# A change to a kernel

A Trainium2 kernel in raw Bass. Each change is traced through the code before it is run; then its result is given, and at the end why.

## The inputs

From the reference program:

~~~python
kernel_name = 'mk_seq_postln_d1_jaxref_r8_bf8921'
_drawn_inputs = setup_inputs
def setup_inputs(seed: int=0):
    np.random.seed(seed)
    _w = jnp.asarray
    def _L0_attn_setup():
        import jax, jax.numpy as jnp
        import numpy as np
        DIM = 128
        HEADS = 16
        DIM_HEAD = 64
        key = jax.random.key(seed)
        ks = jax.random.split(key, 6)
        inner = HEADS * DIM_HEAD
        s = lambda fan_in: 1.0 / np.sqrt(fan_in)
        return {'x': jax.random.normal(ks[0], (4, 512, DIM), dtype=jnp.float32), 'W_qkv': jax.random.normal(ks[1], (DIM, inner * 3), dtype=jnp.float32) * s(DIM), 'W_f': jax.random.normal(ks[2], (DIM_HEAD, DIM_HEAD), dtype=jnp.float32) * s(DIM_HEAD), 'b_f': jax.random.normal(ks[3], (DIM_HEAD,), dtype=jnp.float32) * 0.01, 'W_out': jax.random.normal(ks[4], (inner, DIM), dtype=jnp.float32) * s(inner), 'b_out': jax.random.normal(ks[5], (DIM,), dtype=jnp.float32) * 0.01}
    _L0_attn_in = _L0_attn_setup()
    def _L0_ffn_setup():
        import jax, jax.numpy as jnp
        import numpy as np
        NUM_EXPERTS = 8
        TOP_K = 2
        key = jax.random.key(seed)
        ks = jax.random.split(key, 6)
        B, S, D, F = (2, 256, 128, 512)
        E = NUM_EXPERTS
        sd = 1.0 / np.sqrt(D)
        sf = 1.0 / np.sqrt(F)
        return {'x': jax.random.normal(ks[0], (B, S, D), dtype=jnp.float32), 'gate_w': jax.random.normal(ks[1], (E, D), dtype=jnp.float32) * sd, 'w1': jax.random.uniform(ks[2], (F, E, D), dtype=jnp.float32, minval=-sd, maxval=sd), 'b1': jax.random.uniform(ks[3], (E, F), dtype=jnp.float32, minval=-sd, maxval=sd), 'w2': jax.random.uniform(ks[4], (D, E, F), dtype=jnp.float32, minval=-sf, maxval=sf), 'b2': jax.random.uniform(ks[5], (E, D), dtype=jnp.float32, minval=-sf, maxval=sf)}
    _L0_ffn_in = _L0_ffn_setup()
    _d = {'L0_attn_x': _L0_attn_in['x'], 'L0_attn_W_qkv': _L0_attn_in['W_qkv'], 'L0_attn_W_f': _L0_attn_in['W_f'], 'L0_attn_b_f': _L0_attn_in['b_f'], 'L0_attn_W_out': _L0_attn_in['W_out'], 'L0_attn_b_out': _L0_attn_in['b_out'], 'L0_ffn_gate_w': _L0_ffn_in['gate_w'], 'L0_ffn_w1': _L0_ffn_in['w1'], 'L0_ffn_b1': _L0_ffn_in['b1'], 'L0_ffn_w2': _L0_ffn_in['w2'], 'L0_ffn_b2': _L0_ffn_in['b2']}
    _x0 = _d['L0_attn_x']
    _d['L0_attn_x'] = jax.random.normal(jax.random.fold_in(jax.random.key(seed), 1), (8, 512, 128), dtype=_x0.dtype)
    del _x0
    return _d
def setup_inputs(seed=0):
    import zlib
    import numpy as np
    out = dict(_drawn_inputs(seed))
    spreads = {}
    factors = {'L0_attn_b_f': 8.0, 'L0_attn_b_out': 4.464, 'L0_ffn_b1': 7.025, 'L0_ffn_b2': 4.959}
    for name, (base, spread) in spreads.items():
        noise = np.random.default_rng([zlib.crc32(name.encode()), seed]).standard_normal(out[name].shape)
        drawn = base * np.exp(spread * noise) if base else spread * noise
        out[name] = jnp.asarray(drawn.astype(out[name].dtype))
    for name, factor in factors.items():
        out[name] = (out[name] * factor).astype(out[name].dtype)
    return out
~~~

## The kernel

This version passes the check below. Parts that the changes do not touch are left out, as marked.

~~~python
from contextlib import ExitStack
import numpy as np
import concourse.bass as bass
from concourse import mybir
ALU = mybir.AluOpType
ACT = mybir.ActivationFunctionType
AX_X = mybir.AxisListType.X
F32 = mybir.dt.float32
F32R = mybir.dt.float32r
BF16 = mybir.dt.bfloat16
I32 = mybir.dt.int32
U32 = mybir.dt.uint32
ds = bass.ds
P = 128
D = 128
B, S = 8, 512
N = B * S
TILES = S // P
H, DH = 16, 64
HD = H * DH
CH = HD // P
E, F = 8, 512
FC = F // P
TOPK = 2
PIECES = TILES * TOPK
BLK = 256
NBLK = (N * TOPK + E * (BLK - 1)) // BLK
REGION = N + BLK
SAFE = 6
EARLY = -(-(SAFE * S * TOPK - E * (BLK - 1)) // BLK)
LATE = NBLK - EARLY
ERAS = (4, SAFE, B - 1, B)
def whole(batches):
    return (batches * S * TOPK + E * (BLK - 1)) // BLK
NEEDS = [max(EARLY + E, whole(4)) if g < 4 else whole(6) if g < 6 else whole(g + 1) for g in range(B)]
FETCH = {30: 0, 31: 1, 33: 2, 34: 3, 37: 4, 38: 5}
STAT_AT = {**{28 + q: (q,) for q in range(8)}, 37: (8,), 38: (9,), 39: (10,), 40: (11, 12, 13)}
CHAIN_AT = {36: (0, 4, 0), 37: (0, 4, 1), 40: (4, 7, None)}
NORM_AT = {38: 0}
PAIRED = 8
RELAYED = (3, *(2 for _ in range(1, B - 1)), CH)
COPIES = 8
HALVED = NBLK - 2
ROW = D + 4
XS_ROWS = E * REGION + BLK
NOWHERE = E * REGION
LN_EPS = 1e-5
NORM_EPS = 1e-6
RSQRT_SEED = float(0x5F3759DF)
SLOTS = 6
ROW_SLOTS = 10
KT_SLOTS = 4
W_ROW = 2 * F + FC + D
SPLIT_AT = {1: ((0, 2), (1, 5)), **{b: ((b, 3),) for b in range(2, B)}}
W_SLOTS = 8
_C = {}
_at = 0
for _name, _n in (("ident", P), ("tri", P), ("ones", P), ("mask", CH * 32), ("iota", E), ("dest", B * TILES * TOPK),
                  ("first", E), ("block", NBLK), ("step", 16), ("turn", len(ERAS) * E), ("take", 2), ("spread", HD)):
    _C[_name] = (_at, _at + _n)
    _at += _n
C_COLS = _at
QUAD = 32
def shape_constants():
    c = np.zeros((P, C_COLS), np.float32)
    def put(name, value):
        lo, hi = _C[name]
        value = np.asarray(value, np.float32).reshape(-1, hi - lo)
        c[:len(value) if len(value) > 1 else P, lo:hi] = value
    p = np.arange(P)
    put("ident", np.eye(P))
    put("tri", p[:, None] < p[None, :])
    put("ones", np.ones((P, P)))
# ... lines 74 to 87 left out
def program(nc, x, xT, wqkvT, wf, bf, wout, bout, gwT, w12, consts, out):
    ctx = ExitStack()
    with ctx:
        def sb(name, shape, dt=F32):
            return ctx.enter_context(nc.sbuf_tensor(name, shape, dt))
        def pb(name, shape, dt=F32):
            return ctx.enter_context(nc.psum_tensor(name, shape, dt))
        def sem(name):
            return ctx.enter_context(nc.semaphore(name))
        wb = nc.dram_tensor("expert_weights", [E, P, W_ROW], F32, kind="Internal").ap()
        xs = nc.dram_tensor("expert_rows", [XS_ROWS, ROW], F32, kind="Internal").ap()
        rs = nc.dram_tensor("normalisers", [CH, 2, COPIES, S], F32, kind="Internal").ap()
        ys = nc.dram_tensor("expert_results", [TOPK * N, D], F32, kind="Internal").ap()
        cst = sb("cst", [P, _C["spread"][0]])
        def con(name, rows=P):
            lo, hi = _C[name]
            return cst[0:rows, lo:hi]
# ... lines 105 to 128 left out
        gw = sb("gw", [P, E])
        turn_gate = sb("turn_gate", [P, P + E])
        ones_b = sb("ones_b", [P, P], BF16)
        tri_b = sb("tri_b", [P, P], BF16)
# ... lines 133 to 201 left out
        def copies_at(c, p):
            def tokens(q):
                return x_raw[:, q * TILES:(q + 1) * TILES, :].rearrange("p t d -> p (t d)")
            return (tokens(max(p - 1, 0)), bc[:, 0, :], bc[:, 1, :], tokens(p), gm[:, 0:S], gm[:, S:])[c - 2]
        def spread_upto(p):
            return sum(RELAYED[0:p])
        def copied_upto(p):
            return CH * p - spread_upto(p)
        def arrivals(c, p):
            return 16 * sum(c >= RELAYED[q] for q in range(p + 1))
        def bank_of(n):
            return n % 2 if n >= PAIRED else 0
        def result_at(n, t):
            return psX2[bank_of(n)][:, 0:D] if n >= HALVED and t else psY2[bank_of(n)][:, t, :]
        def before(n):
            return n if n <= PAIRED else n - 1
        in_ident, in_bf, in_c, in_fold, in_x0, in_x, in_small = (
            sem(n) for n in ("in_ident", "in_bf", "in_c", "in_fold", "in_x0", "in_x", "in_small"))
        cleared, zero_ready, filled = (sem(n) for n in ("cleared", "zero_ready", "filled"))
        cast, fold_pe, fold_hi, fold_lo, mean_pe, gwc_ready = (
            sem(n) for n in ("cast", "fold_pe", "fold_hi", "fold_lo", "mean_pe", "gwc_ready"))
        xT_h, xT_l, x_h, x_l = (sem(n) for n in ("xT_h", "xT_l", "x_h", "x_l"))
        kT_pe, kT_done, kr_pe, k_h, k_l, q_pe, q_done, g_pe, g_done, m_pe, m_first, m_second = (
# ... lines 225 to 246 left out
        N_STEPS, LN_STEPS, ST_STEPS, ROUTE_STEPS = 3, 12, 2 * TILES, 23
        TOP_AT, HOT_AT = 11, 14
        class Steps:
            def __init__(self, eng, which, done):
                self.eng, self.which, self.n = eng, which, done
            def __call__(self, ins):
                ins.then_inc(self.which, 1)
                self.n = self.n + 1
            def wait(self):
                self.eng.wait_ge(self.which, self.n)
        def wait_alone(eng, which, value):
            eng.wait_ge(which, value)
            eng.nop(nofuse=True)
# ... lines 260 to 282 left out
            def load_w1(ex):
                sp.dma_start(w1_raw[ex % 2], w12[ex, :, 0:F]).then_inc(in_w1[ex % 2], 16)
# ... lines 285 to 288 left out
            def keep_split(ex):
                sp.wait_ge(w1_l, ex + 1)
                sp.dma_start(wb[ex, :, 0:2 * F], w1_split[ex % 2].bitcast(F32)).then_inc(w1_out[ex % 2], 16)
                if ex + 2 < E:
                    load_w1(ex + 2)
# ... lines 294 to 318 left out
            def load_weights(n):
                expert = sp.value_load(tabi[0:1, 0, n:n + 1], min_val=0, max_val=E - 1)
                if n >= W_SLOTS:
                    sp.wait_ge(e_y, n - W_SLOTS + 1)
                sp.dma_start(w_raw[n % W_SLOTS], wb[ds(expert, 1), :, :].rearrange("a p n -> (a p) n")).then_inc(e_w[n % W_SLOTS], 16)
            def load_rows(n):
                first = sp.value_load(tabi[0:1, 1, n:n + 1], min_val=0, max_val=NOWHERE)
                sp.dma_start(xrow[n % ROW_SLOTS], xs[ds(first, BLK), :].rearrange("(c p) d -> p c d", p=P)).then_inc(e_x[n % ROW_SLOTS], 16)
# ... lines 327 to 336 left out
            def fetch(g):
                wait_stored(NEEDS[g])
                sp.dma_start(pair[g], y_v[:, g * TILES:(g + 1) * TILES, :, :]).then_inc(f_in[g], 16)
            def clear_end(ex):
                end = sp.value_load(endi[0:1, ex:ex + 1], min_val=ex * REGION, max_val=(ex + 1) * REGION - BLK)
                sp.dma_start(xs[ds(end, BLK), :].rearrange("(p f) c -> p (f c)", p=P),
                             zeros[:, :, :].rearrange("p f c -> p (f c)")).then_inc(padded, 16)
            def wait_stored(blocks_):
                for u in range(min(ROW_SLOTS, blocks_)):
                    sp.wait_ge(e_out[u], 32 * ((blocks_ - 1 - u) // ROW_SLOTS + 1))
# ... lines 347 to 372 left out
                sp.wait_ge(f_out[g], 16 if g < B - 1 else 32)
        FEW = 2
        @block.gpsimd
        def _(pool):
            pool.memset(wfd[:, :], 0.0).then_inc(cleared, 1)
            pool.memset(x1[:, 0:2 * CH, :], 0.0).then_inc(cleared, 1)
            def low(out_, full_, hi_):
                return pool.tensor_tensor(out_, full_, hi_.bitcast(F32), ALU.subtract)
            def scatter(o, pieces):
                if pieces[0] == 0:
                    pool.wait_ge(filled_rows, o + 1)
                    pool.wait_ge(route, ROUTE_STEPS * (o + 1))
                for i in pieces:
                    j, k = i // TOPK, i % TOPK
                    pool.indirect_dma_start(xs, bass.IndirectOffsetOnAxis(ap=pos_2[o % 2][:, j, k:k + 1], axis=0),
                                            rows_2[o % 2][:, j, k, :], None).then_inc(scattered_2[o % 2] if o < SAFE else scattered_last[o - SAFE], 16)
            def normalise(c, p):
                pool.wait_ge(bc_in[c], arrivals(c, p))
                if c >= 4:
                    pool.wait_ge(o_pe, CH * p + c - 3)
                pool.tensor_tensor(qn[:, c % 4, :], q_act[:, c, :], copies_at(c, p), ALU.mult).then_inc(qn_copied, 1)
            pool.wait_ge(xT_h, 1)
            low(xT_lo[:, :], xT_raw[:, 0:S], xT_hi[:, :]).then_inc(xT_l, 1)
            for b in range(B + 1):
                if b < B:
                    pool.wait_ge(x_h, b + 1)
                    low(x_lo[:, :, :], x_raw[:, b * TILES:(b + 1) * TILES, :], x_hi[:, :, :]).then_inc(x_l, 1)
                if b >= 2:
                    scatter(b - 2, range(FEW))
                if 1 <= b < B:
                    for c in range(RELAYED[b - 1], CH):
                        normalise(c, b - 1)
                if b >= 2:
                    if b == B:
                        pool.wait_ge(o_pe, CH * (b - 1) + 4)
                    scatter(b - 2, range(FEW, PIECES))
                if b + 1 < B:
                    pool.wait_ge(xT_h, b + 2)
                    low(xT_lo[:, :], xT_raw[:, (b + 1) * S:(b + 2) * S], xT_hi[:, :]).then_inc(xT_l, 1)
            def store(n):
                u, r = n % SLOTS, n % ROW_SLOTS
                for c in range(2):
                    pool.wait_ge((e_y1, e_y)[c], n + 1)
                    pool.indirect_dma_start(ys, bass.IndirectOffsetOnAxis(ap=xrow[r][:, c, D:D + 1].bitcast(I32), axis=0),
                                            yrow[u][:, c, :], None, bounds_check=TOPK * N - 1, oob_is_err=False).then_inc(e_out[r], 16)
            for n in range(NBLK):
                if 4 <= n < 4 + PIECES // 2:
                    scatter(B - 1, (2 * (n - 4), 2 * (n - 4) + 1))
                store(n)
            pool.wait_ge(f_last[1], 16)
            pool.tensor_tensor(pair[B - 1][:, 2:, 0, :], pair[B - 1][:, 2:, 0, :], pair[B - 1][:, 2:, 1, :], ALU.add).then_inc(f_pool, 1)
        @block.tensor
        def _(pe):
            mm = pe.matmul
            def three(outp, a_hi, a_lo, b_hi, b_lo, start=True, stop=True):
                mm(outp, a_hi, b_hi, start=start, stop=False)
                mm(outp, a_hi, b_lo, start=False, stop=False)
                return mm(outp, a_lo, b_hi, start=False, stop=stop)
            pe.wait_ge(zero_ready, 1)
            for _ in range(10):
                mm(psS[:, 0:P], zeros[:, 0, 0:P], zeros[:, 0, 0:P], start=True, stop=True)
            pe.wait_ge(in_fold, 48)
            for c in range(CH):
                last = mm(psA[:, 1, c * P:(c + 1) * P], wqkvT_sb[:, CH + c, :], wfd[:, :], start=True, stop=True)
                if c % 4 == 3:
                    last.then_inc(fold_pe, 1)
            def fold_queries():
                pe.wait_ge(in_fold_q, 16)
                for c in range(CH):
                    last = mm(psG[:, c // 4, c % 4 * P:(c % 4 + 1) * P], wqkvT_sb[:, c, :], wfd[:, :], start=True, stop=True)
                last.then_inc(fold_pe, 1)
            def gate_mean():
                pe.wait_ge(in_c, 16)
                pe.wait_ge(in_small, 32)
                mm(psS[:, 0:E], con("ones"), gw[:, :], start=True, stop=True).then_inc(mean_pe, 1)
            def fold_values():
                pe.wait_ge(in_fold_v, 48)
                pe.wait_ge(cast, 6)
                for cc in range(CH):
                    if cc == 2:
                        pe.wait_ge(gwc_ready, 2)
                    if cc == 4:
                        pe.wait_ge(fold_lo, 3)
                    last = mm((psO, psS, psG[:, 0, :], psG[:, 1, :])[cc // 2][:, cc % 2 * 256:(cc % 2 + 1) * 256],
                              wqkvT_sb[:, 2 * CH + cc, :], woutd[:, cc, :, :], start=True, stop=True)
                    if cc % 2:
                        last.then_inc(fold_pe, 1)
            def logits(p):
                pe.wait_ge(zT_done, p + 1)
                pe.wait_ge(route, ROUTE_STEPS * p)
                for j in range(TILES):
                    last = mm(z_at[j], zT[:, j * P:(j + 1) * P], turn_gate[:, :], start=True, stop=True)
                last.then_inc(z_pe, 1)
            def ranks(o):
                pe.wait_ge(route, ROUTE_STEPS * o + HOT_AT)
                pe.wait_ge(x1_done, TILES * (o + 1))
                mm(psS_c[:, :, :], tri_b[:, :], hot_sum[:, :, :], start=True, stop=False)
                for j in range(TILES):
                    last = mm(psS_c[:, j + 1:, :], ones_b[:, :], hot_sum[:, j:j + 1, :].broadcast_to([P, TILES - j, E]),
                              start=False, stop=j == TILES - 1)
                last.then_inc(c_pe, 1)
            def attention(b):
                cur, prev = b < B, 1 <= b <= B
                p = b - 1
                def keys(c):
                    if c == 0:
                        pe.wait_ge(xT_l, b + 1)
                    if c >= 2:
                        pe.wait_ge(kT_done, CH * b + c - 1)
                    if b == 0 and c % 4 == 0:
                        pe.wait_ge(fold_lo, 1 + c // 4)
                    at = slice(c * P, (c + 1) * P)
                    three(bankA[c % 2], wk_hi[:, at], wk_lo[:, at], xT_hi[:, :], xT_lo[:, :]).then_inc(kT_pe, 1)
                def turn_keys(c):
                    pe.wait_ge(kT_done, CH * b + c + 1)
                    if c == 0 and prev:
                        pe.wait_ge(m_first, b)
                    if c == 0 and b == 0:
                        pe.wait_ge(in_ident, 16)
                    if c == 1 and prev:
                        pe.wait_ge(m_second, b)
                    if c == 1 and b == 0:
                        pe.wait_ge(fold_lo, 2)
                    if c >= 2:
                        pe.wait_ge(k_l, CH * b + c - 1)
                    for t in range(TILES):
                        at = slice(t * P, (t + 1) * P)
                        last = pe.transpose(bankA[2 + c % 2][:, at], kT[:, (CH * b + c) % KT_SLOTS, at], con("ident"))
                    last.then_inc(kr_pe, 1)
                def spread_norm(c):
                    if c == 0:
                        pe.wait_ge(r_l, p + 1)
                        pe.wait_ge(spread_ready, 1)
                    if c < 2:
                        pe.wait_ge(g_done, 2 * (p + 1))
                    else:
                        pe.wait_ge(qn_done, spread_upto(p) + c - 1)
                    mm(psG[:, c % 2, :], spread[:, c, :], r_hl[:, :], start=True, stop=True).then_inc(bc_pe, 1)
                def output(c):
                    if c == 0:
                        pe.wait_ge(m_first, b)
                        pe.wait_ge(x1_done, TILES * p)
                    if c == CH // 2:
                        pe.wait_ge(m_second, b)
                    if cur and c >= RELAYED[p]:
                        pe.wait_ge(qn_copied, copied_upto(p) + c - RELAYED[p] + 1)
                    else:
                        pe.wait_ge(qn_done, spread_upto(p) + c + 1)
                    mm(psO[:, :], mixed[:, c, :], qn[:, c % 4, :], start=c == 0, stop=c == CH - 1).then_inc(o_pe, 1)
                def queries(c):
                    if c < 2:
                        pe.wait_ge(kT_done, CH * b + c + 7)
                    elif c < 4:
                        pe.wait_ge(k_l, CH * b + c + 5)
                    else:
                        pe.wait_ge(q_done, CH * b + c - 3)
                    at = slice(c * P, (c + 1) * P)
                    three(bankA[c % 4], wq_hi[:, at], wq_lo[:, at], xT_hi[:, :], xT_lo[:, :]).then_inc(q_pe, 1)
                def norms():
                    pe.wait_ge(ks_done, b + 1)
                    pe.wait_ge(q_done, CH * (b + 1))
                    if prev:
                        pe.wait_ge(qn_done, spread_upto(b))
                    else:
                        pe.wait_ge(fold_lo, 7)
                    for c in range(CH):
                        at = slice(c % 4 * QUAD, (c % 4 + 1) * QUAD)
                        last = mm(psG[at, 1, :], ksd[:, c, :], q_act[:, c, :], start=c < 4, stop=c >= 4, tile_position=(0, c % 4 * QUAD))
                    last.then_inc(n_pe, 1)
# ... lines 542 to 556 left out
                def mix(half):
                    pe.wait_ge(g_done, 2 * b + half + 1)
                    for i in range(H // 2):
                        h, a = half * H // 2 + i, i % 2
                        last = mm(bankA[2 + half][a * DH:(a + 1) * DH, i // 2 * D:(i // 2 + 1) * D], gm[:, h * DH:(h + 1) * DH],
                                  vo[:, h * D:(h + 1) * D], start=True, stop=True, tile_position=(0, a * DH))
                    last.then_inc(m_pe, 1)
# ... lines 564 to 569 left out
                for c in range(CH):
                    if cur and c and c + 1 < CH:
                        keys(c + 1)
                    if prev and c + 1 < RELAYED[p]:
                        spread_norm(c + 1)
                    if cur:
                        turn_keys(c)
                    if b == 0 and c == 2:
                        fold_queries()
                    if b == 0 and c == 3:
                        gate_mean()
                    if b == B and c == CH - 1:
                        turn_rows(0)
                    if prev and c >= behind:
                        output(c - behind)
                if prev:
# ... lines 586 to 606 left out
            def turn_rows(n):
                pe.wait_ge(e_x[n % ROW_SLOTS], 16 * (n // ROW_SLOTS) + 16)
                if n == 0:
                    pe.wait_ge(qn_done, spread_upto(B - 1) + CH - 1)
                else:
                    pe.wait_ge(e_Tl, before(n))
                for c in range(2):
                    last = pe.transpose(psX2[bank_of(n)][:, c * P:(c + 1) * P], xrow[n % ROW_SLOTS][:, c, 0:D], con("ident"))
                last.then_inc(e_T, 1)
            def choose(n):
                if n == 0:
                    pe.wait_ge(w2_in, 16)
                if n in (0, EARLY):
                    pe.wait_ge(table, 2 if n == 0 else 4)
                return pe.value_load(tabi[0:1, 0, n:n + 1], min_val=0, max_val=E - 1)
            def first_layer(n):
                v = n % 2
                u = n % W_SLOTS
                pe.wait_ge(e_Tl, n + 1)
                pe.wait_ge(e_w[u], 16 * (n // W_SLOTS) + 16)
                if n >= 2:
                    pe.wait_ge(e_gelu, FC * (n - 1))
                at = slice(v * BLK, (v + 1) * BLK)
                for c in range(FC):
                    three(psH[v][:, c, :], w1_slot[u][:, c * P:(c + 1) * P], w1_slot[u][:, F + c * P:F + (c + 1) * P],
                          xT_hi[:, at], xT_lo[:, at]).then_inc(e_up, 1)
            def second_layer(n, expert):
                v = n % 2
                pe.wait_ge(e_gelu, FC * (n + 1))
                if n >= 1:
                    pe.wait_ge(e_y0, before(n))
                for t in range(2):
                    for c in range(FC):
                        last = mm(result_at(n, t), hT[v][:, c, t * P:(t + 1) * P], w2_all[:, ds(expert * (FC * D) + c * D, D)], start=c == 0, stop=c == FC - 1)
                    if n >= HALVED and t == 0:
                        last.then_inc(e_half, 1)
                last.then_inc(e_down, 1)
# ... lines 644 to 655 left out
                    expert = choose(n - 1)
                if n == 4:
                    ranks(B - 1)
        @block.scalar
        def _(act):
            def hi(out_, in_, func=ACT.Copy, **kw):
                return act.activation(out_, in_, func, **kw)
            act.wait_ge(cleared, 1)
            for r in (0, DH):
                act.dma_start(wfd[r:r + DH, r:r + DH], wf).then_inc(in_fold, 16)
            for r in (0, DH):
                act.dma_start(bf_col[r:r + DH, :], bf.rearrange("(d a) -> d a", a=1)).then_inc(in_bf, 16)
            act.dma_start(cst[:, 0:P], consts[:, 0:P]).then_inc(in_ident, 16)
            act.wait_ge(zero_ready, 1)
            act.activation(warm[:, 0:1], zeros[:, 0, 0:1], ACT.Copy).then_inc(warmed, 1)
            act.wait_ge(in_x0, 16)
            hi(xT_hi[:, :], xT_raw[:, 0:S]).then_inc(xT_h, 1)
            for i in range(2):
                act.wait_ge(fold_pe, i + 1)
                hi(wk_hi[:, i * 512:(i + 1) * 512], psA[:, 1, i * 512:(i + 1) * 512]).then_inc(fold_hi, 1)
            act.wait_ge(in_bf, 32)
            def exponents(o):
                act.wait_ge(route, ROUTE_STEPS * o + TOP_AT)
                act.activation(tope[:, :, :], topd[:, :, :], ACT.Exp).then_inc(exp_done, 1)
            def fill(o):
                if o >= 2:
                    act.wait_ge(scattered_2[o % 2], 16 * TILES * TOPK * (o // 2))
                act.wait_ge(x1_done, TILES * (o + 1))
                hi(rows_2[o % 2][:, :, :, 0:D], x1[:, o * TILES:(o + 1) * TILES, None, :].broadcast_to([P, TILES, TOPK, D]), scale=0.5).then_inc(filled_rows, 1)
            def first_norm(p):
                act.wait_ge(route, ROUTE_STEPS * p + 2)
                for j in range(TILES):
                    act.activation(x1[:, p * TILES + j, :], z_at[j][:, 0:D], ACT.Identity,
                                   bias=ln[:, 3, j:j + 1], scale=ln[:, 1, j:j + 1]).then_inc(x1_done, 1)
            def attention(b):
                cur, prev = b < B, 1 <= b <= B
                p = b - 1
                def key(c):
                    act.wait_ge(kT_pe, CH * b + c + 1)
                    n = CH * b + c
                    if n >= KT_SLOTS:
                        act.wait_ge(kr_pe, n - KT_SLOTS + 1)
                        act.wait_ge(ksum_done, (n - KT_SLOTS) // 2 + 1)
                    hi(kT[:, n % KT_SLOTS, :], bankA[c % 2], ACT.Relu, bias=bf_col[:, 0:1]).then_inc(kT_done, 1)
                def key_hi(c):
                    act.wait_ge(kr_pe, CH * b + c + 1)
                    if c == 0:
                        act.wait_ge(g_pe, 2 * b)
                    hi(k_hi[:, :, c * P:(c + 1) * P], bankA[2 + c % 2].rearrange("p (t d) -> p t d", d=P)).then_inc(k_h, 1)
                def query(c):
                    act.wait_ge(q_pe, CH * b + c + 1)
                    if b == 0 and c == 6:
                        act.wait_ge(spread_ready, 1)
                    if prev:
                        act.wait_ge(n_pe, b)
                        if c >= RELAYED[p]:
                            act.wait_ge(qn_copied, copied_upto(p) + c - RELAYED[p] + 1)
                        else:
                            act.wait_ge(qn_done, spread_upto(p) + c + 1)
                    hi(q_act[:, c, :], bankA[c % 4], ACT.Relu, bias=bf_col[:, 0:1]).then_inc(q_done, 1)
                def tokens_hi():
                    if b == 0:
                        act.wait_ge(in_xr0, 16)
                    act.wait_ge(g_pe, 2 * b)
                    hi(x_hi[:, :, :], x_raw[:, b * TILES:(b + 1) * TILES, :]).then_inc(x_h, 1)
                if cur:
                    key(0)
                    if b:
                        tokens_hi()
                for c in range(CH):
                    if cur and c + 1 < CH:
                        key(c + 1)
                    if cur:
                        key_hi(c)
                    for ex, at in SPLIT_AT.get(b, ()):
                        if c == at:
                            act.wait_ge(in_w1[ex % 2], 16 * (ex // 2 + 1))
                            if ex >= 2:
                                act.wait_ge(w1_out[ex % 2], 16 * (ex // 2))
                            hi(w1_split[ex % 2][:, 0:F], w1_raw[ex % 2]).then_inc(w1_h, 1)
                    if b == 0 and c == 4:
                        act.wait_ge(fold_pe, 3)
                        hi(wq_hi[:, :], psG[:, :, :].rearrange("p a s -> p (a s)")).then_inc(fold_hi, 1)
                    if b == 0 and c == 5:
                        tokens_hi()
                if cur:
                    for c in range(CH):
                        query(c)
                if cur:
                    if prev:
                        first_norm(p)
                    if b + 1 < B:
                        if b == 0:
                            act.wait_ge(in_x, 32)
                        act.wait_ge(q_pe, CH * (b + 1))
                        hi(xT_hi[:, :], xT_raw[:, (b + 1) * S:(b + 2) * S]).then_inc(xT_h, 1)
                    if prev:
                        exponents(p)
                    def gram_copy(h):
                        act.wait_ge(g_pe, 2 * b + h + 1)
                        if h == 0:
                            act.wait_ge(m_pe, 2 * b)
                        hi(gm[:, h * 512:(h + 1) * 512], psG[:, h, :]).then_inc(g_done, 1)
                    def norm_half(h):
                        half = slice(h * S // 2, (h + 1) * S // 2)
                        act.wait_ge(n_step, N_STEPS * b + 2 + h)
                        hi(r_hi[:, half], rn[:, 1, half]).then_inc(r_h, 1)
                        hi(r_rest[:, half], rn[:, 1, half], scale=con("take")[:, 1:2]).then_inc(r_h, 1)
                    gram_copy(0)
                    if prev:
                        fill(p)
                    act.wait_ge(r_l, b)
                    norm_half(0)
                    if b == B - 1:
                        norm_half(1)
                    gram_copy(1)
                    if b < B - 1:
                        norm_half(1)
                    act.wait_ge(m_pe, 2 * b + 1)
                    act.wait_ge(o_pe, CH * b)
                    hi(mixed[:, 0:CH // 2, :], bankA[2].rearrange("p (c d) -> p c d", d=D)).then_inc(m_first, 1)
            for b in range(B + 1):
                attention(b)
            act.activation(warm[:, 1:2], zeros[:, 0, 0:1], ACT.Gelu_apprx_tanh).then_inc(warmed, 1)
            def last_norm(g):
                act.wait_ge(f_ln, LN_STEPS * (1 if g < 4 else 2 if g < B - 1 else 3))
                some = TILES if g < B - 1 else 2
                for t in range(some):
                    i = g * TILES + t
                    act.activation(pair[g][:, t, 1, :], pair[g][:, t, 0, :], ACT.Identity,
                                   bias=ln[:, 3, i:i + 1], scale=ln[:, 1, i:i + 1]).then_inc(f_norm, 1)
                act.wait_ge(f_norm, TILES * g + some)
                act.dma_start(out_v[:, g * TILES:g * TILES + some, :], pair[g][:, 0:some, 1, :]).then_inc(f_out[g], 16)
            def gelu(n):
                v, u = n % 2, n % W_SLOTS
                act.wait_ge(e_w[u], 16 * (n // W_SLOTS) + 16)
                for c in range(FC):
                    act.wait_ge(e_up, FC * n + c // 2 * 2 + 2)
                    if c == 0 and n >= 2:
                        act.wait_ge(e_down, n - 1)
                    act.activation(hT[v][:, c, :], psH[v][:, c, :], ACT.Gelu_apprx_tanh,
                                   bias=w_raw[u][:, 2 * F + c:2 * F + c + 1]).then_inc(e_gelu, 1)
            for n in range(NBLK + 1):
                if n < NBLK:
                    act.wait_ge(e_T, n + 1)
                    if n >= 2:
                        act.wait_ge(e_up, FC * (n - 1))
                    v = n % 2
                    hi(xT_hi[:, v * BLK:(v + 1) * BLK], psX2[bank_of(n)], scale=2.0).then_inc(e_Th, 1)
                if n >= 1:
                    gelu(n - 1)
                if n == 3:
                    first_norm(B - 1)
                    exponents(B - 1)
                if n == 4:
                    fill(B - 1)
                if n in NORM_AT:
                    last_norm(NORM_AT[n])
            for g in range(1, B):
                last_norm(g)
        @block.vector
        def _(dve):
            def lo(out_, full_, hi_):
                return dve.tensor_tensor(out_, full_, hi_.bitcast(F32), ALU.subtract)
# ... lines 820 to 844 left out
            for i in range(2):
                dve.wait_ge(fold_hi, i + 1)
                at_ = slice(i * 512, (i + 1) * 512)
                lo(wk_lo[:, at_], psA[:, 1, at_], wk_hi[:, at_]).then_inc(fold_lo, 1)
            first_ = con("first", 1)
            tb = Steps(dve, tab_step, 0)
            def remember(i):
                tb(dve.tensor_tensor(hist[:, i, :], base[0:1, :], first_, ALU.subtract))
            def count(lo_, n):
                tb.wait()
                rows_ = slice(lo_, lo_ + n)
                tb(dve.tensor_scalar(whole_i[:, rows_, :], hist[:, rows_, :], float(BLK - 1), None, ALU.add))
                tb.wait()
                tb(dve.tensor_scalar(whole_i[:, rows_, :], whole_i[:, rows_, :], 8, None, ALU.logical_shift_right))
                tb.wait()
                tb(dve.tensor_copy(upto[:, rows_, :], whole_i[:, rows_, :]))
                tb.wait()
            def running(pair, n, shifts):
                for i, by in enumerate(shifts):
                    old, new = pair[i % 2], pair[(i + 1) % 2]
                    tb(dve.tensor_tensor(new[:, 16:16 + n], old[:, 16:16 + n], old[:, 16 - by:16 - by + n], ALU.add))
                    tb.wait()
                return pair[len(shifts) % 2]
            def place_blocks(cum, n):
                eras = n // E
                tb(dve.scalar_tensor_tensor(at_row[:, 0:n].rearrange("p (a e) -> p a e", e=E), at_row[:, 0:n].rearrange("p (a e) -> p a e", e=E),
                                            float(BLK), first_[:, None, :].broadcast_to([1, eras, E]), ALU.mult, ALU.add))
                tb.wait()
                tb(dve.tensor_tensor(jump[:, 0:n - 1], at_row[:, 1:n], at_row[:, 0:n - 1], ALU.subtract))
                if eras > 2:
                    tb(dve.tensor_scalar(jump[:, n - 1:n], at_row[:, n - 1:n], -1.0, float(NOWHERE), ALU.mult, ALU.add))
            def gone(cum, n, k):
                table_ = (past if n == EARLY else late_past)[0][:, 0:n * k].rearrange("p (n k) -> p n k", k=k)
                tb(dve.tensor_tensor(table_, cum[:, None, 16:16 + k].broadcast_to([1, n, k]),
                                     con("block", 1)[:, 0:n, None].broadcast_to([1, n, k]), ALU.is_le))
                tb.wait()
            def weighted(by, n, k):
                table_, scaled = ((past if n == EARLY else late_past)[i][:, 0:n * k].rearrange("p (n k) -> p n k", k=k) for i in range(2))
                tb(dve.tensor_tensor(scaled, table_, by[:, None, 0:k].broadcast_to([1, n, k]), ALU.mult))
            def summed(to, n, k):
                scaled = (past if n == EARLY else late_past)[1][:, 0:n * k].rearrange("p (n k) -> p n k", k=k)
                tb.wait()
                tb(dve.tensor_reduce(tab[:, to, 0:n], scaled, AX_X, ALU.add))
                tb.wait()
            def write_table(lo_, n):
                tb(dve.scalar_tensor_tensor(tab[:, 2, 0:n], con("block", 1)[:, 0:n], float(BLK), tab[:, 1, 0:n], ALU.mult, ALU.add))
                tb.wait()
                dve.tensor_copy(tabi[:, 0, lo_:lo_ + n], tab[:, 0, 0:n]).then_inc(table, 1)
                dve.tensor_scalar(tabi[:, 1, lo_:lo_ + n], tab[:, 2, 0:n], at_row[:, 0:1], float(NOWHERE), ALU.add, ALU.min).then_inc(table, 1)
            def early_table(part):
# ... lines 895 to 910 left out
                if part == 3:
                    weighted(con("turn", 1), EARLY, 2 * E)
                    summed(0, EARLY, 2 * E)
                if part == 4:
# ... lines 915 to 917 left out
            def late_table(part):
# ... lines 919 to 940 left out
                if part == 3:
                    weighted(con("turn", 1), LATE, n)
                if part == 4:
                    summed(0, LATE, n)
# ... lines 945 to 949 left out
            class Router:
                def __init__(self, o):
                    self.o, self.step = o, Steps(dve, route, ROUTE_STEPS * o + 2)
                def pick(self):
                    step = self.step
                    wait_alone(dve, step.which, step.n)
                    for j in range(TILES):
                        step(dve.max(top[:, j, :], logit[:, j, :]))
                    wait_alone(dve, step.which, step.n)
                    for j in range(TILES):
                        step(dve.max_index(topi[:, j, :], top[:, j, :], logit[:, j, :]))
                    step(dve.tensor_tensor(topd[:, :, :], top[:, :, :], top[:, :, 0:1].broadcast_to([P, TILES, 8]), ALU.subtract))
                def mark(self):
                    step = self.step
                    step.wait()
                    step(dve.tensor_copy(topf[:, :, :], topi[:, :, 0:TOPK]))
                    step.wait()
                    step(dve.tensor_tensor(hot[:, :, :, :].rearrange("p t k e -> p (t k) e"),
                                           con("iota")[:, None, :].broadcast_to([P, TILES * TOPK, E]),
                                           topf[:, :, :].rearrange("p t k -> p (t k)")[:, :, None].broadcast_to([P, TILES * TOPK, E]),
                                           ALU.is_equal))
                    step.wait()
                    step(dve.tensor_tensor(hot_sum[:, 0:TILES, :], hot[:, :, 0, :], hot[:, :, 1, :], ALU.add))
                def weigh(self):
# ... lines 974 to 983 left out
                    step(dve.tensor_copy(rows_2[o % 2][:, :, :, D].bitcast(I32),
                                         con("dest")[:, o * TILES * TOPK:(o + 1) * TILES * TOPK].rearrange("p (t k) -> p t k", k=TOPK)))
                def place(self):
                    step, o = self.step, self.o
# ... lines 988 to 991 left out
                    step(dve.tensor_tensor(picked[:, :, :, :], hot[:, :, :, :],
                                           rank[:, :, None, :].broadcast_to([P, TILES, TOPK, E]), ALU.mult))
                    step.wait()
                    step(dve.tensor_reduce(posf[:, :, :], picked[:, :, :, :], AX_X, ALU.add))
                    step.wait()
                    step(dve.tensor_copy(pos_2[o % 2][:, :, :], posf[:, :, :]))
                    if o + 1 in ERAS:
                        remember(1 + ERAS.index(o + 1))
            def means(p):
                dve.wait_ge(z_pe, p + 1)
                st = Steps(dve, st_step, ST_STEPS * p)
                for j in range(TILES):
                    st(dve.bn_stats(stats[:, j, :], z_at[j][:, 0:D]))
                wait_alone(dve, st.which, st.n)
                for j in range(TILES):
                    st(dve.bn_aggr(mv[:, j, :], stats[:, j, :]))
                st.wait()
            def scale_logits(p):
                norm_steps(Steps(dve, ln_step, LN_STEPS * p), slice(0, TILES))
                dve.wait_ge(ln_step, LN_STEPS * (p + 1))
                some = TILES - 1
                dve.tensor_tensor(logit[:, 0:some, :], psO_l, ln[:, 1, 0:some][:, :, None].broadcast_to([P, some, E]),
                                  ALU.mult).then_inc(route, 1)
                dve.tensor_tensor(logit[:, some, :], z_at[some][:, D:], ln[:, 1, some:TILES].broadcast_to([P, E]),
                                  ALU.mult).then_inc(route, 1)
            def rows_low(n):
                at = slice(n % 2 * BLK, (n % 2 + 1) * BLK)
                dve.wait_ge(e_Th, n + 1)
                dve.scalar_tensor_tensor(xT_lo[:, at], psX2[bank_of(n)], 2.0, xT_hi[:, at].bitcast(F32), ALU.mult, ALU.subtract).then_inc(e_Tl, 1)
            def attention(b):
                cur, prev = b < B, 1 <= b <= B
                p = b - 1
                router = routers[p] if cur and prev else None
                def normalise(c):
                    dve.wait_ge(bc_pe, spread_upto(p) + c + 1)
                    if c >= 4:
                        dve.wait_ge(o_pe, CH * p + c - 3)
                    dve.tensor_tensor(qn[:, c % 4, :], q_act[:, c, :], psG[:, c % 2, :], ALU.mult).then_inc(qn_done, 1)
                def key_lo(c):
                    dve.wait_ge(k_h, CH * b + c + 1)
                    at = slice(c * P, (c + 1) * P)
                    lo(k_lo[:, :, at], bankA[2 + c % 2].rearrange("p (t d) -> p t d", d=P), k_hi[:, :, at]).then_inc(k_l, 1)
                def column_sums(i):
                    n = CH * b + 2 * i
                    dve.wait_ge(kT_done, n + 2)
                    if i == 0:
                        dve.wait_ge(ks_done, b)
                    dve.tensor_reduce(ksum[:, 2 * i:2 * i + 2], kT[:, n % KT_SLOTS:n % KT_SLOTS + 2, :], AX_X, ALU.add).then_inc(ksum_done, 1)
                def mixed_second(b):
                    dve.wait_ge(m_pe, 2 * b + 2)
                    dve.wait_ge(o_pe, CH * b)
                    dve.tensor_copy(mixed[:, CH // 2:, :], bankA[3].rearrange("p (c d) -> p c d", d=D)).then_inc(m_second, 1)
                for c in range(CH):
                    if prev and (b == B or c < RELAYED[p]):
                        normalise(c)
                    if b == B and c == 2:
                        mixed_second(B - 1)
                    if b == B and c == 3:
                        routers[B - 2].weigh()
                    if b == B and c == 5:
                        routers[B - 2].place()
                    if cur and c:
                        key_lo(c - 1)
                    if cur and c % 2 and (c < CH // 2 or b == B - 1):
                        column_sums(c // 2)
                    if b == B - 1 and c % 2 == 0:
                        early_table(c // 2)
                    for ex, at in SPLIT_AT.get(b, ()):
                        if c == at + 1:
                            dve.wait_ge(w1_h, ex + 1)
                            lo(w1_split[ex % 2][:, F:], w1_raw[ex % 2], w1_split[ex % 2][:, 0:F]).then_inc(w1_l, 1)
                    if b == 0 and c == 4:
                        dve.wait_ge(in_c, 16)
                        dve.wait_ge(in_ident, 16)
                        dve.tensor_copy(ones_b[:, :], con("ones")).then_inc(cast, 1)
                        dve.tensor_copy(tri_b[:, :], con("tri")).then_inc(cast, 1)
                        dve.tensor_copy(base[:, :], con("first")).then_inc(cast, 1)
                    if b == 0 and c == 6:
                        dve.wait_ge(mean_pe, 1)
                        dve.wait_ge(in_small, 32)
                        dve.tensor_copy(turn_gate[:, 0:P], con("ident")).then_inc(gwc_ready, 1)
                        dve.scalar_tensor_tensor(turn_gate[:, P:], psS[:, 0:E], -1.0 / D, gw[:, :], ALU.mult, ALU.add).then_inc(gwc_ready, 1)
                        dve.wait_ge(fold_hi, 3)
                        lo(wq_lo[:, :], psG[:, :, :].rearrange("p a s -> p (a s)"), wq_hi[:, :]).then_inc(fold_lo, 1)
                if cur:
                    key_lo(CH - 1)
                if b == 0:
                    for i, src in enumerate((psO[:, :], psS[:, :], psG[:, 0, :], psG[:, 1, :])):
                        dve.wait_ge(fold_pe, 4 + i)
                        dve.tensor_copy(vo[:, i * 512:(i + 1) * 512], src).then_inc(fold_lo, 1)
                    dve.wait_ge(in_spread, 16)
                    dve.tensor_copy(spread[:, :, :], spread_raw[:, :, :]).then_inc(spread_ready, 1)
                if b == B:
                    rows_low(0)
                if prev:
                    dve.wait_ge(o_pe, CH * b)
                    dve.scalar_tensor_tensor(zT[:, :], psO[:, :], bout_col[:, 0:1], xT_raw[:, p * S:(p + 1) * S],
                                             ALU.add, ALU.add).then_inc(zT_done, 1)
                if b < B - 1:
                    for i in range(CH // 4, CH // 2):
                        column_sums(i)
                if cur:
                    dve.wait_ge(ksum_done, CH // 2 * (b + 1))
                    dve.wait_ge(n_pe, b)
                    dve.tensor_tensor(ksd[:, :, :], con("mask").rearrange("p (c h) -> p c h", h=QUAD),
                                      ksum[:, :, None].broadcast_to([P, CH, QUAD]), ALU.mult).then_inc(ks_done, 1)
                if b == B - 1:
                    early_table(4)
                if cur and prev:
                    means(p)
                    scale_logits(p)
                    router.pick()
                if cur:
                    dve.wait_ge(n_pe, b + 1)
                    ns = Steps(dve, n_step, N_STEPS * b)
                    ns(dve.tensor_scalar(rn[:, 0, :], psG[:, 1, :], NORM_EPS, None, ALU.add))
                    if prev:
                        router.mark()
                    ns.wait()
                    for h in range(2):
                        half = slice(h * S // 2, (h + 1) * S // 2)
                        ns(dve.reciprocal(rn[:, 1, half], rn[:, 0, half]))
                    if 1 <= b < B - 1:
                        router.weigh()
                        router.place()
                    dve.wait_ge(r_h, 4 * (b + 1))
                    dve.scalar_tensor_tensor(r_hl[:, :], r_hi[:, :].bitcast(F32), con("take")[:, 0:1], r_rest[:, :],
                                             ALU.mult, ALU.add).then_inc(r_l, 1)
                    if b < B - 1:
                        mixed_second(b)
            routers = [Router(o) for o in range(B)]
            for b in range(B + 1):
                attention(b)
            def result(n):
                u, r = n % SLOTS, n % ROW_SLOTS
                dve.wait_ge(e_down, n + 1)
                if n >= SLOTS:
                    dve.wait_ge(e_out[(n - SLOTS) % ROW_SLOTS], 32 * ((n - SLOTS) // ROW_SLOTS + 1))
                dve.tensor_tensor(yrow[u][:, :, :], psY2[bank_of(n)], b2_bc[n % W_SLOTS], ALU.add).then_inc(e_y0, 1)
                dve.wait_ge(e_y0, n + 1)
                for c in range(2):
                    dve.scalar_tensor_tensor(yrow[u][:, c, :], yrow[u][:, c, :], xrow[r][:, c, D + 1:D + 2], xrow[r][:, c, 0:D],
                                             ALU.mult, ALU.add).then_inc((e_y1, e_y)[c], 1)
            def last_result(n, c):
                k = 2 * (n - HALVED) + c
                u, r = n % SLOTS, n % ROW_SLOTS
                dve.wait_ge((e_half, e_down)[c], (n - HALVED + 1, n + 1)[c])
                dve.wait_ge(e_out[(n - SLOTS) % ROW_SLOTS], 32 * ((n - SLOTS) // ROW_SLOTS + 1))
                dve.tensor_tensor(yrow[u][:, c, :], result_at(n, c), b2_bc[n % W_SLOTS][:, c, :], ALU.add).then_inc(e_y0, 1)
                dve.wait_ge(e_y0, HALVED + k + 1)
                dve.scalar_tensor_tensor(yrow[u][:, c, :], yrow[u][:, c, :], xrow[r][:, c, D + 1:D + 2], xrow[r][:, c, 0:D],
                                         ALU.mult, ALU.add).then_inc((e_y1, e_y)[c], 1)
            def last_means(g, tiles, arrived):
                dve.wait_ge(arrived, 16)
                at = slice(tiles[0], tiles[-1] + 1)
                dve.tensor_tensor(pair[g][:, at, 0, :], pair[g][:, at, 0, :], pair[g][:, at, 1, :], ALU.add).then_inc(f_sum, 1)
                dve.wait_ge(f_sum, 2 * g + tiles[0] // 2 + 1)
                st = Steps(dve, f_stats, 2 * (g * TILES + tiles[0]))
                for t in tiles:
                    st(dve.bn_stats(stats[:, g * TILES + t, :], pair[g][:, t, 0, :]))
                wait_alone(dve, st.which, st.n)
                for t in tiles:
                    st(dve.bn_aggr(mv[:, g * TILES + t, :], stats[:, g * TILES + t, :]))
                st.wait()
            def last_chain(lo_, hi_, part=None):
                at = LN_STEPS * (0 if lo_ < 4 else 1 if lo_ < B - 1 else 2)
                norm_steps(Steps(dve, f_ln, at + (5 if part else 0)), slice(lo_ * TILES, hi_ * TILES), part)
            last_router = routers[B - 1]
            for n in range(NBLK + 2):
                if 1 <= n < NBLK:
                    rows_low(n)
# ... lines 1163 to 1206 left out
def kernel(L0_attn_x, L0_attn_W_qkv, L0_attn_W_f, L0_attn_b_f, L0_attn_W_out, L0_attn_b_out,
# ... lines 1208 to 1210 left out
    def f(a):
        return np.ascontiguousarray(a)
# ... lines 1213 to 1224 left out
    args = {n: nc.dram_tensor(n, a.shape, mybir.dt.from_np(a.dtype), kind="ExternalInput").ap() for n, a in arrays.items()}
    out = nc.dram_tensor("out", (B, S, D), F32, kind="ExternalOutput").ap()
# ... lines 1227 to 1230 left out
~~~

## The check

Each version is built for the chip and then run in the instruction-level simulator with its race detector on. The run must end, and the outputs must be finite and agree with the reference within bounds. A version can fail by a data race, a semaphore race, a deadlock, NaN or inf, wrong values, a read of memory that it has not written, or a refusal by the build. The simulator fills memory that was never written with NaN and refuses most reads of bytes that still belong to an earlier tile.

## Change 1, to the kernel above

~~~diff
--- before.py
+++ after.py
@@ -733,10 +733,10 @@
                             if ex >= 2:
                                 act.wait_ge(w1_out[ex % 2], 16 * (ex // 2))
                             hi(w1_split[ex % 2][:, 0:F], w1_raw[ex % 2]).then_inc(w1_h, 1)
-                    if b == 0 and c == 4:
+                    if b == 0 and c == 3:
                         act.wait_ge(fold_pe, 3)
                         hi(wq_hi[:, :], psG[:, :, :].rearrange("p a s -> p (a s)")).then_inc(fold_hi, 1)
-                    if b == 0 and c == 5:
+                    if b == 0 and c == CH - 1:
                         tokens_hi()
                 if cur:
                     for c in range(CH):
@@ -1069,7 +1069,6 @@
                     if b == 0 and c == 6:
                         dve.wait_ge(mean_pe, 1)
                         dve.wait_ge(in_small, 32)
-                        dve.tensor_copy(turn_gate[:, 0:P], con("ident")).then_inc(gwc_ready, 1)
                         dve.scalar_tensor_tensor(turn_gate[:, P:], psS[:, 0:E], -1.0 / D, gw[:, :], ALU.mult, ALU.add).then_inc(gwc_ready, 1)
                         dve.wait_ge(fold_hi, 3)
                         lo(wq_lo[:, :], psG[:, :, :].rearrange("p a s -> p (a s)"), wq_hi[:, :]).then_inc(fold_lo, 1)
@@ -1079,6 +1078,7 @@
                     for i, src in enumerate((psO[:, :], psS[:, :], psG[:, 0, :], psG[:, 1, :])):
                         dve.wait_ge(fold_pe, 4 + i)
                         dve.tensor_copy(vo[:, i * 512:(i + 1) * 512], src).then_inc(fold_lo, 1)
+                    dve.tensor_copy(turn_gate[:, 0:P], con("ident")).then_inc(gwc_ready, 1)
                     dve.wait_ge(in_spread, 16)
                     dve.tensor_copy(spread[:, :, :], spread_raw[:, :, :]).then_inc(spread_ready, 1)
                 if b == B:
~~~

### Trace

1. The hunks in order.
 - Scalar engine, b = 0: the `wq_hi` copy from both banks of `psG` moves from c == 4 to c == 3 (`fold_pe` wait 3, `fold_hi` third increment).
 - Scalar engine, b = 0: `tokens_hi()` moves from c == 5 to c == CH - 1 = 7 (`in_xr0`, `x_hi`, `x_h`).
 - Vector engine, b = 0, c == 6: the copy of `con("ident")` into `turn_gate[:, 0:P]` with its `gwc_ready` increment is removed.
 - Vector engine, b = 0, after the loop of four `vo` copies: the same copy with its `gwc_ready` increment is added.

2. Hunk one: can the scalar engine block at c = 3 on `act.wait_ge(fold_pe, 3)`? The increments of `fold_pe` are two from the start loop (`c % 4 == 3` at c = 3 and 7), the third from `fold_queries`, and four from `fold_values`. PE runs `fold_queries()` at its c == 2, after `turn_keys(2)`. That needs `kT_done` 3 and `k_l` 1, which come from key(2) and key_hi(0), both issued by the scalar engine before its c = 3 copy. Also, key(4), issued just before at c = 3, waits `kT_pe` 5, which PE gives in its c = 3 after `fold_queries`. So the wait is met, provided the input load `in_fold_q` lands.

3. Does the earlier `wq_hi` copy touch anything still in use? It reads `psG` after `fold_pe` 3. The next printed writers of `psG` are `fold_values` at cc >= 4, behind `pe.wait_ge(fold_lo, 3)`. That third `fold_lo` is the vector engine's `wq_lo`, after `dve.wait_ge(fold_hi, 3)`. The ordering is unchanged.

4. Hunk two: who needs `x_h` 1? Pool waits `pool.wait_ge(x_h, b + 1)` at b = 0, after it has already issued the low part of `xT` with `xT_l` 1. PE's keys at b = 0 need only `xT_l` 1. Pool's following item is `xT_h` 2, given by the scalar engine later than c = 7. A later `x_h` delays Pool and the gram products (partly left out) but nothing the scalar engine needs for c = 5..7 in the printed lines. No loop appears here.

5. Hunks three and four: who waits on `gwc_ready`? In `fold_values`:
 `if cc == 2: pe.wait_ge(gwc_ready, 2)`.
 The two printed increments are the identity copy and the `scalar_tensor_tensor` into `turn_gate[:, P:]`. The wait protects `psS`, which `gate_mean` wrote and the latter op reads, before cc = 2 and 3 overwrite it.

6. Walk the vector engine at b = 0. At c == 6 it waits `mean_pe` 1 and `in_small` 32, then writes the gate part: `gwc_ready` = 1. It then waits `fold_hi` 3 and issues `wq_lo`: `fold_lo` = 3. After `key_lo(7)` it enters the four-copy loop. At i = 0, `dve.wait_ge(fold_pe, 4)`; at i = 1, `dve.wait_ge(fold_pe, 5)`; then 6 and 7. Only after i = 3 does the moved copy raise `gwc_ready` to 2.

7. Walk PE in `fold_values`. cc = 0 and 1 write `psO`, and cc = 1 raises `fold_pe` to 4. At cc = 2 it waits for `gwc_ready` 2, with the value at 1. `fold_pe` 5 comes from cc = 3, behind that wait.

8. Does another path break the loop? Vector at i = 1 needs `fold_pe` 5; PE needs `gwc_ready` 2; the missing increment sits behind i = 1 on the same vector stream. The engines' instruction streams block in order on such waits. `fold_pe` has no other printed increment, and the call site of `fold_values` is left out. Its placement cannot help: the vector engine cannot pass the loop until all four pairs run, and cc = 2 cannot run until the vector engine passes the loop. A hidden third `gwc_ready` increment would be needed, and the printed pair already matches the wait of 2.

9. The moved copy itself is legal: an SBUF to SBUF fp32 copy, with `in_ident` already waited at c == 4. Its reader, `logits`, runs after `zT_done`, much later. No data fault precedes the stall in the printed lines.

10. Weighing: the first two hunks only shift work safely. The moved `gwc_ready` increment closes a certain cycle between PE at cc = 2 (waiting 2, seeing 1) and the vector engine at i = 1 (waiting 5, seeing 4), on every schedule. The forecast is a deadlock in batch 0.

Verdict before the run: it deadlocks (chance of passing: 2 in 100).

### Result

The version deadlocked.

~~~text
DeadlockException: Deadlock detected!
simulate(): machine quiescent with 56 timeline(s) still parked — deadlock:
  core 0 I-1609: parked on SemWait { wait: SyncWait { sync_type: semaphore, id: 116, ant_name: Some("xT_h"), wait_mode: sem_ge_imm, wait_value: Some(2), wait_reg: None }, receive_overhead_ns: 35 }
  core 0 I-2389: parked on SemWait { wait: SyncWait { sync_type: semaphore, id: 115, ant_name: Some("gwc_ready"), wait_mode: sem_ge_imm, wait_value: Some(2), wait_reg: None }, receive_overhead_ns: 29 }
[cut]
~~~

## Trying a fix

Steps 7 and 8 found this: the message's `gwc_ready` wait for 2 is PE's at cc == 2. The `xT_h` wait for 2 is Pool's, stalled downstream. The message is cut. The second `gwc_ready` increment must precede the `fold_pe` waits, still outside c == 6.

~~~diff
--- before.py
+++ after.py
@@ -1076,8 +1076,8 @@
                     key_lo(CH - 1)
                 if b == 0:
+                    dve.tensor_copy(turn_gate[:, 0:P], con("ident")).then_inc(gwc_ready, 1)
                     for i, src in enumerate((psO[:, :], psS[:, :], psG[:, 0, :], psG[:, 1, :])):
                         dve.wait_ge(fold_pe, 4 + i)
                         dve.tensor_copy(vo[:, i * 512:(i + 1) * 512], src).then_inc(fold_lo, 1)
-                    dve.tensor_copy(turn_gate[:, 0:P], con("ident")).then_inc(gwc_ready, 1)
                     dve.wait_ge(in_spread, 16)
                     dve.tensor_copy(spread[:, :, :], spread_raw[:, :, :]).then_inc(spread_ready, 1)
~~~

After `key_lo(CH - 1)` the vector engine raises `gwc_ready` to 2 before it waits for any `fold_pe` of `fold_values`, so PE can pass cc == 2. `key_lo(CH - 1)` rests on PE's turned keys, not on `fold_values`, which likely stands after the key loop. Counts are unchanged. The remaining risk is a hidden conflict of the earlier `wq_hi` copy or the later `tokens_hi()` with a left-out line; it looks small. Chance of passing: 91 in 100.

The patched version passed the check.

The run confirms that the deadlock is gone with `turn_gate[:, 0:P]` copied before the loop of `vo` copies; the patched version was not run on a chip. It cures the fault. It gives up the copy's place behind that loop, though the copy stays out of `c == 6`. "must precede the `fold_pe` waits" is too strong: after the wait for 4 would do. The place of `fold_values` is a guess. No run tested the other hunks alone.

## Why change 1 failed

An engine cannot reach an increment placed after a wait that depends on it. The rule follows from the code, where each engine's waits block its own later instructions. In the kernel before the change both increments stood at `c == 6`, ahead of the loop.

On a chip (not run) the same circular wait would hang; the Trainium skill's page on debugging hangs lists unsatisfiable semaphore waits as a usual cause.

The trace in hindsight. Steps 6 to 8 decided it, and the run of the patched version agrees.

Step 2 is false in one detail: it says `kT_done` 3 and `k_l` 1 "come from key(2) and key_hi(0), both issued by the scalar engine". `k_l` is raised by the vector engine's `key_lo(0)`, after `key_hi(0)` gives `k_h` 1. The wait is still met. Step 4 is too narrow where it says that PE's keys at b = 0 "need only `xT_l` 1": `keys(c)` also waits on `kT_done` from c = 2 on, and on `fold_lo` at c = 0 and 4; none of these depends on `x_h` in the printed lines, so its conclusion stands.

Step 8 left the call site of `fold_values` unseen and argued that its place cannot matter; the deadlock agrees. Step 3's claim about `psG` writers is limited to printed lines, and step 4's gram products rest partly on left-out ones. The patched version passed with both scalar-engine hunks in place.

To carry over. When an increment is moved past waits on the same engine, check whether any of those waits depends on a consumer that needs that increment. If one does, keep the increment ahead of that wait.
